# A change to a kernel

A Trainium2 kernel in raw Bass. Each change is traced through the code before it is run; then its result is given, and at the end why.

## The inputs

The reference program's inputs, by name, type and shape:

~~~text
x: float32 [64, 64, 256]
cond_1024: float32 [64, 256]
mask_Bx1x1xS_ff0: float32 [64, 1, 1, 64]
L0_cond_c_attn_w: float32 [256, 768]
L0_cond_c_attn_b: float32 [768]
L0_cond_c_proj_w: float32 [256, 256]
L0_cond_c_proj_b: float32 [256]
L0_cond_uk_w: float32 [256, 256]
L0_cond_uk_b: float32 [256]
L0_cond_uv_w: float32 [256, 256]
L0_cond_uv_b: float32 [256]
L0_attn_Wq: float32 [256, 256]
L0_attn_bq: float32 [256]
L0_attn_Wk: float32 [256, 256]
L0_attn_bk: float32 [256]
L0_attn_Wv: float32 [256, 256]
L0_attn_bv: float32 [256]
L0_attn_gamma: float32 [256]
L0_attn_beta: float32 [256]
L0_cond2_Wx: float32 [256, 1024]
L0_cond2_Wh: float32 [256, 1024]
L0_cond2_b: float32 [1024]
L0_ffn_w_gate: float32 [704, 256]
L0_ffn_w_up: float32 [704, 256]
L0_ffn_w_down: float32 [256, 704]
~~~

## The kernel

This version passes the check below. Parts that the changes do not touch are left out, as marked.

~~~python
from contextlib import ExitStack
import concourse.bass as bass
from concourse import mybir
from concourse.alu_op_type import AluOpType as ALU
F32 = mybir.dt.float32
F16 = mybir.dt.float16
BF16 = mybir.dt.bfloat16
ACT = mybir.ActivationFunctionType
AX = mybir.AxisListType
B = 64
S = 64
D = 256
H = 16
HD = D // H
FF = 704
BLK = 16
P = 128
C = D // P
NT = B * S // P
KEYS = S + 1
# ... lines 21 to 28 left out
W_A = 32.0
# ... lines 30 to 33 left out
SCORE = W_A * W_A * HD ** 0.5
# ... lines 35 to 45 left out
class Tile:
    def __init__(self, loop, b):
        self.loop, self.b, self.parity = loop, b, b % 2
    def number(self):
        return self.b if self.loop is None else self.loop * 2 + self.b
    def pair(self):
        return self.b // 2 if self.loop is None else self.loop + self.b // 2
    def count(self, nth=1, per=1, back=0):
        c = per * (self.b - back) + nth
        return c if self.loop is None else self.loop * (2 * per) + c
    def pair_count(self, back=0):
        c = 16 * (self.b // 2 - back + 1)
        return c if self.loop is None else self.loop * 16 + c
def after(eng, sem, value):
    if isinstance(value, int) and value <= 0:
        return
    eng.wait_ge(sem, value)
def pipeline(eng, depth, step, first=4):
    last = NT - 2
# ... lines 65 to 80 left out
    def __init__(self, sb, name, n, room=None, small=None):
# ... lines 82 to 87 left out
    def round(self, dve, src, n, work, count, magnet_ready, ready_count, steps=range(1, STEPS + 1)):
# ... lines 89 to 109 left out
def program(nc, ctx, inp, out):
    (x, cond, mask, attn_w, attn_b, proj_w, proj_b, uk_w, uk_b, uv_w, uv_b, wq, bq, wk, bk, wv, bv,
     gamma, beta, lstm_wx, lstm_wh, lstm_b, w_gate, w_up, w_down, x_columns) = inp
    def sb(name, shape, dt=F32):
        return ctx.enter_context(nc.sbuf_tensor(name, shape, dt))
    def sem(name):
        return ctx.enter_context(nc.semaphore(name))
    pair01 = ctx.enter_context(nc.psum_tensor("bank01", [P, 2 * 512], F32))
    bank2 = ctx.enter_context(nc.psum_tensor("bank2", [P, 512], F32))
    bank = [pair01[:, 0:512], pair01[:, 512:1024], bank2[:, :]]
# ... lines 120 to 123 left out
    o_ps = [bank[4 + e][:, 0:2 * (HD + 1) * (H // 2)].rearrange("p (h m n) -> p h m n", m=2, n=HD + 1) for e in range(2)]
    o_wide = wide[:, 512:1536].rearrange("p (e n) -> p e n", e=2)
# ... lines 126 to 133 stand in the diff
    x1_steps = x1_dram.rearrange("(b s) d -> s b d", s=S)
# ... lines 135 to 140 stand in the diff
    head_col = sb("head_col", [P, P // HD])
    causal = sb("causal", [P, KEYS])
    ones_bf = sb("ones_bf", [96, P], BF16)
# ... lines 144 to 151 left out
    bias_bf = {"attn": bias_rows[:, 0:3 * D], "proj": bias_rows[:, 3 * D:4 * D], "kv2": bias_rows[:, 4 * D:6 * D],
               "lstm": sb("lstm_b_bf", [96, 2, 4, P], BF16)}
    attn16 = sb("attn16", [P, 2, C, 3 * D], F16)
# ... lines 155 to 165 left out
    kimg16 = sb("kimg16", [B, H, 4, HD], F16)
    vimg_rows = sb("vimg_rows", [B, H, HD + 1])
    kimgT = sb("kimgT", [P, H // 2, B], F16)
# ... lines 169 to 183 stand in the diff
    pT = sb("pT", [P, H, P], F16)
    o_rec = sb("o_rec", [P, H])
    o_sum = sb("o_sum", [P, H, HD])
    o_rows = sb("o_rows", [P, H, HD])
    onT16 = sb("onT16", [P, 2, D], F16)
# ... lines 189 to 200 left out
    var_eps = sb("var_eps", [P, 1])
# ... lines 202 to 210 stand in the diff
    cell = sb("cell", [P, 2 * B])
# ... lines 212 to 230 left out
    fp4_w = {k: Fp4(sb, f"w_{k}", FFC * D, (ffn_room[:, FFC * D * i:FFC * D * (i + 1)],
                                            hqT16[:, :, :, :].rearrange("p a k n -> p (a k n)").bitcast(BF16)))
# ... lines 233 to 239 stand in the diff
        rstd_ready z_ready zg_ready xb_ready x1_ready x1_hi x1_lo x1T_in x1_stored
        gates_ps sig_if sig_o tanh_g i_g cell_ready tanh_c h_ready h_hi h_lo
        hT_ps magnet_w magnet_x magnet_h up_sb quant_x xq_ready xq_ps xqT_hi xqT_lo gate_ps up_ps gate_sig_ready gate_done hid_ready
        quant_h hq_ready hq_ps hqT_hi hqT_lo down_ps out_ready""".split()
# ... lines 244 to 250 stand in the diff
    x1_loaded = [sem(f"x1_loaded{i}") for i in range(2)]
    out_stored = [sem(f"out_stored{i}") for i in range(2)]
    w_loaded = {k: sem(f"w_loaded_{k}") for k in ("img_b",) +
                ("attn", "proj", "wx", "wh", "wq", "wk", "wv", "uk", "uv", "gate", "up", "down", "small", "cond", "bias_cols",
# ... lines 255 to 327 left out
    parts3 = ((0, 0), (0, 1), (1, 0))
    def mask_count(t):
        c = 32 * (t.b // 2 + 1)
        return c if t.loop is None else t.loop * 32 + c
    def hold(eng, sem, value, passed):
        if isinstance(value, int) and value <= 0:
            return
        eng.wait_ge(sem, value)
        eng.sem_inc(s[passed], 1)
    def halves(t, e):
        return t[:, 8 * e:8 * e + 8].rearrange("p (r s) n -> p s r n", s=2)
# ... lines 339 to 344 stand in the diff
        return t.rearrange("p (c e b) -> p e c b", c=C, e=2)
# ... lines 346 to 348 left out
    def _(sp):
# ... lines 350 to 363 left out
        sp.dma_start(img_b[:, 0:D], uk_b.partition_broadcast(B)).then_inc(w_loaded["img_b"], 16)
        sp.dma_start(img_b[:, D:2 * D], uv_b.partition_broadcast(B)).then_inc(w_loaded["img_b"], 16)
        sp.wait_ge(s["bias_work"], 8)
        at = 0
        for name, n, row in BIASES:
# ... lines 369 to 375 stand in the diff
                     allow_slow_non_contiguous=True).then_inc(small, 16)
        sp.wait_ge(s["bias_stored"], 16 * len(BIASES))
        for i in range(3):
            sp.dma_start(bias_rows[32 * i:32 * i + 1, :], bias_dram[i:i + 1, 0:6 * D]).then_inc(w_loaded["bias"], 16)
# ... lines 380 to 386 stand in the diff
            sp.dma_start(raw("wh", C, G4), rows(lstm_wh)).then_inc(w_loaded["wh"], 16)
# ... lines 388 to 392 left out
        def probs_turn(t, e):
            hold(sp, s["p_lo"], t.count(e + 1, 2), "sp_passed")
            hold(sp, s["pv_ps"], t.count(e + 1, 2, back=1), "sp_passed")
            r = slice(8 * e, 8 * e + 8)
            sp.dma_start_transpose(pT[:, r, :], p16[:, r].rearrange("p h i k -> p (h i k)")).then_inc(pT_in[e], 16)
# ... lines 398 to 437 stand in the diff
            _, _, _, t = tiles
            if t:
                q = t.parity
                after(sp, s["out_ready"], t.count(back=2))
                if t.loop is None and t.b == 0:
                    sp.wait_ge(s["ffn_done"], len(ffn_plan))
                for e in range(2):
                    sp.dma_start(x1_res[64 * e:64 * e + 64, q, :], x1_steps[t.number() * 2 + e]).then_inc(x1_loaded[q], 16)
                after(sp, s["out_ready"], t.count())
                for e in range(2):
                    sp.dma_start(out_steps[t.number() * 2 + e], out_rows[64 * e:64 * e + 64, q, :]).then_inc(out_stored[q], 16)
        pipeline(sp, 4, step, first=6)
        for q in range(2):
            sp.wait_ge(out_stored[q], 16 * NT)
    @block.gpsimd
    def _(pool):
# ... lines 454 to 470 left out
        pool.affine_select(out=c, in_=c, compare_op=ALU.is_ge, fill=MASK_OUT * SCORE, base=0,
                           pattern=[[-1, S]], channel_multiplier=1).then_inc(s["ident_zero"], 1)
# ... lines 473 to 478 left out
        def shift(t, e):
            r = slice(8 * e, 8 * e + 8)
            pool.wait_ge(s["max_ready"], t.count(e + 1, 2))
            pool.tensor_tensor(prob[:, r, :], prob[:, r, :], row_max[:, r, None].to_broadcast([P, 8, KEYS]),
                               ALU.subtract).then_inc(s["shifted"], 1)
        def probs_lo(t, e):
            r = slice(8 * e, 8 * e + 8)
            pool.wait_ge(s["p_hi"], t.count(e + 1, 2))
            pool.tensor_tensor(p16[:, r, 1, :], prob[:, r, 0:S], p16[:, r, 0, :], ALU.subtract).then_inc(s["p_lo"], 1)
# ... lines 488 to 526 stand in the diff
                    pool.wait_ge(s["quant_w"], Fp4.STEPS * (f + 1))
                    pool.tensor_tensor(blocks(fp4_w[k].value, n), blocks(fp4_w[k].value, n), spread(fp4_w[k].scale, n),
                                       ALU.mult).then_inc(s["scaled_w"], 1)
                pool.wait_ge(s["ctx_div"], t4.count())
# ... lines 531 to 540 stand in the diff
                pool.tensor_tensor(rstd[:, :], var_eps[:, :], neg_half[:, :], ALU.pow).then_inc(s["rstd_ready"], 1)
        pipeline(pool, 5, step, first=10)
        def step(tiles):
            _, t2, _, t4 = tiles
            if t4:
                pool.wait_ge(s["quant_h"], t4.count(Fp4.STEPS, Fp4.STEPS))
                after(pool, s["hq_ps"], t4.count(back=1))
                pool.tensor_tensor(blocks(hq, FF), blocks(fp4_h.value, FF), spread(fp4_h.scale, FF),
                                   ALU.mult).then_inc(s["hq_ready"], 1)
            if t2:
                pool.wait_ge(s["quant_x"], t2.count(Fp4.STEPS, Fp4.STEPS))
                after(pool, s["xq_ps"], t2.count(back=1))
                pool.tensor_tensor(blocks(xq, D), blocks(fp4_x.value, D), spread(fp4_x.scale, D),
                                   ALU.mult).then_inc(s["xq_ready"], 1)
        pipeline(pool, 4, step)
    @block.tensor
    def _(pe):
# ... lines 558 to 585 left out
        def product(dst, lhs, rhs, first):
            for c in range(C):
                for a, b in parts3:
                    last = pe.matmul(dst, lhs(a, c), rhs(b, c), start=first and c == 0 and a == b,
                                     stop=c == C - 1 and (a, b) == parts3[-1], skip_group_check=True)
# ... lines 591 to 627 stand in the diff
            pe.wait_ge(pT_in[e], t.count(per=16, nth=16))
            if e == 0:
                pe.wait_ge(s["v_lo"], t.count())
                after(pe, s["o_norm"], t.count(back=1))
            for side in range(2):
                for r in range(4):
                    for b in range(2):
                        q = slice(64 * b, 64 * b + 64)
                        last = pe.matmul(o_ps[e][q, 2 * r + side, :, :], pT[:, 8 * e + 4 * side + r, q],
                                         v16[:, t.parity, b, :, 8 * e + 2 * r + side, 0:HD + 1], start=True, stop=True,
                                         skip_group_check=True)
            last.then_inc(s["pv_ps"], 1)
# ... lines 640 to 644 left out
        def project(t):
            pe.wait_ge(s["onT_lo"], t.count())
            bias(bank[6][:, 0:D], "proj", 0, D)
            product(bank[6][:, 0:D], lambda a, c: onT16[:, a, P * c:P * c + P], lambda b, c: proj16[:, b, c, :],
                    False).then_inc(s["y_ps"], 1)
        def linear_q(t):
            pe.wait_ge(s["yT_lo"], t.count())
            after(pe, s["ctx_div"], t.count(back=1))
            for m in range(C):
                last = product(bank[7][:, D + P * m:D + P * m + P], lambda a, c: lin16[:, a, c, P * m:P * m + P],
                               lambda b, c: yT16[:, b, P * c:P * c + P], True)
            last.then_inc(s["q2_ps"], 1)
# ... lines 657 to 660 left out
        def outer(t):
# ... lines 662 to 678 left out
        def ffn_transpose(t4, place):
            for i in ffn_units(t4, place):
                if i == 0:
                    pe.wait_ge(s["scaled_w"], len(FP4_JOBS))
                    pe.wait_ge(s["o_norm"], NT)
                if i >= len(FFN_BANKS):
                    pe.wait_ge(s["ffn_done"], i - len(FFN_BANKS) + 1)
                for dst, src in ffn_plan[i][0](bank[FFN_BANKS[i % len(FFN_BANKS)]]):
                    p = src.shape[0]
                    last = pe.transpose(dst, src, ident[0:p, 0:p])
                last.then_inc(s["ffn_ps"], 1)
        def half_cols(w, a, c, h):
            return w[:, a, c, :].rearrange("p (j h u) -> p h j u", j=4, h=2)[:, h]
        def lstm_bias(t, e):
            after(pe, s["h_lo"], t.count(e, 2))
            for h in range(2):
                pe.matmul(bank[e][B * h:B * h + B, :], ones_bf[:, 0:B], bias_bf["lstm"][:, h, :, :], start=True, stop=False,
                          skip_group_check=True)
# ... lines 697 to 704 left out
        def lstm_state(t, e):
            for done, parts in (("h_hi", ((0, 0), (0, 1))), ("h_lo", ((1, 0),))):
                pe.wait_ge(s[done], t.count(e + 1, 2))
                for c in range(C):
                    for m, a in parts:
                        for h in range(2):
                            last = pe.matmul(bank[e][B * h:B * h + B, :], h16[:, m, c, :], half_cols(wh16, a, c, h),
                                             start=False, stop=True, skip_group_check=True)
# ... lines 713 to 754 stand in the diff
            lstm_products(t, e)
        def gate_up(t, part):
# ... lines 757 to 764 left out
            if part:
                last.then_inc(s["up_ps" if part == 2 else "gate_ps"], 1)
        def h_transpose(t, e):
            pe.wait_ge(s["h_ready"], t.count(e + 1, 2))
            pe.transpose(bank[e][:, 0:P], h_rows[:, t.parity, e, :], ident[:, :]).then_inc(s["hT_ps"], 1)
# ... lines 770 to 816 left out
    def _(act):
# ... lines 818 to 830 left out
        def chore(t, place):
# ... lines 832 to 840 stand in the diff
                after(act, s[free], t.count(back=1))
            act.copy(dst, src).then_inc(s[done], 1)
        def exp(t, e):
            act.wait_ge(s["shifted"], t.count(e + 1, 2))
            r = slice(8 * e, 8 * e + 8)
            act.activation(prob[:, r, :], prob[:, r, :], ACT.Exp, scale=1.0 / SCORE).then_inc(s["probs"], 1)
        def probs_hi(t, e):
# ... lines 848 to 850 left out
            act.copy(p16[:, r, 0, :], prob[:, r, 0:S]).then_inc(s["p_hi"], 1)
        def ffn_hi(t4, *places):
            for i in [i for place in places for i in ffn_units(t4, place)]:
                act.wait_ge(s["ffn_ps"], i + 1)
                _, ps, dst, _, factor = ffn_plan[i]
# ... lines 856 to 865 stand in the diff
# ... lines 866 to 868 left out
# ... lines 869 to 874 stand in the diff
                act.activation(k2[:, :], bank[6][:, 0:D], ACT.Relu, scale=1.0 / W_L).then_inc(s["k2_sb"], 1)
                act.activation(v2[:, :, 0:P], bank[6][:, D:2 * D].rearrange("p (c n) -> p c n", c=C), ACT.Copy,
# ... lines 877 to 905 stand in the diff
                after(act, s["resid"], t3.count(back=1))
# ... lines 907 to 912 stand in the diff
        x_hi(Tile(None, 0))
# ... lines 914 to 925 left out
        def lstm_hi(t, e):
            act.wait_ge(s["hT_ps"], t.count(e + 1, 2))
            act.copy(h16[:, 0, :, :].rearrange("p c b -> p (c b)"), bank[e][:, 0:P]).then_inc(s["h_hi"], 1)
        def step(tiles):
# ... lines 930 to 953 left out
            if t2:
                act.wait_ge(s["xq_ps"], t2.count())
                after(act, s["up_ps"], t2.count(back=1))
                act.copy(by_chunk(xqT16[:, 0, :]), by_half(bank[2][:, D:2 * D])).then_inc(s["xqT_hi"], 1)
# ... lines 958 to 961 left out
    def _(dve):
# ... lines 963 to 967 left out
# ... lines 968 to 974 stand in the diff
# ... lines 975 to 982 left out
        def image_rows():
# ... lines 984 to 987 left out
            dve.tensor_tensor(img_rows[:, :], bank[7][0:B, :], img_b[:, :], ALU.add).then_inc(work, 1)
            dve.wait_ge(work, 2)
            dve.tensor_scalar(kimg16[:, :, 0, :], rows_of(0), W_A, None, ALU.mult)
            dve.tensor_scalar(kimg16[:, :, 2, :], rows_of(0), W_A, None, ALU.mult).then_inc(work, 1)
            dve.tensor_scalar(vimg_rows[:, :, 0:HD], rows_of(1), W_A, None, ALU.mult).then_inc(work, 1)
            dve.wait_ge(work, 4)
            dve.scalar_tensor_tensor(out=kimg16[:, :, 1, :], in0=rows_of(0), scalar=W_A, in1=kimg16[:, :, 0, :],
                                     op0=ALU.mult, op1=ALU.subtract).then_inc(work, 1)
# ... lines 996 to 998 left out
            dve.tensor_tensor(h16[:, 1, :, :], condT[:, :, :], h16[:, 0, :, :], ALU.subtract).then_inc(s["h_lo"], 1)
# ... lines 1000 to 1031 left out
        dve.tensor_copy(causal[S:P, :], causal[0:S, :]).then_inc(s["v16_zero"], 1)
# ... lines 1033 to 1052 left out
        def chore(t, half):
            if t and t.loop is None:
                for do in chores.get((t.b, half), []):
                    do()
        def lo(t, dst, src, high, ready, done):
# ... lines 1058 to 1076 stand in the diff
            after(dve, s["shifted"], t.count(e + 1, 2, back=1))
            dve.tensor_reduce(row_max[:, 8 * e:8 * e + 8], prob[:, 8 * e:8 * e + 8, :], AX.X, ALU.max)\
                .then_inc(s["max_ready"], 1)
        def ffn_lo(t4, place):
            for i in ffn_units(t4, place):
                dve.wait_ge(s["ffn_hi"], i + 1)
                _, ps, high, dst, factor = ffn_plan[i]
                lo_part(dve, dst, ps(bank[FFN_BANKS[i % len(FFN_BANKS)]]), factor, high).then_inc(s["ffn_done"], 1)
# ... lines 1085 to 1117 stand in the diff
                    ps = bank[7 - b][:, 0:C * (P + 2)].rearrange("p (m n) -> p m n", m=C)
                    dve.tensor_tensor(kv_bd[:, b, :, 0:P], ps[:, :, 0:P], head_mask[:, None, :].to_broadcast([P, C, P]), ALU.mult)
# ... lines 1120 to 1135 stand in the diff
                    .then_inc(s["den_ready"], 1)
                dve.wait_ge(s["den_ready"], t4.count())
                dve.reciprocal(den_rec[:, :], den[:, :]).then_inc(s["den_inv"], 1)
                dve.wait_ge(s["den_inv"], t4.count())
                after(dve, s["resid"], t4.count(back=1))
                for m in range(C):
                    r = den_rec[:, 8 * m:8 * m + 8, None].to_broadcast([P, 8, HD])
# ... lines 1143 to 1155 stand in the diff
                dve.wait_ge(s["stats_ready"], t4.count())
                after(dve, s["var_ready"], t4.count(back=1))
            if t3:
                lo(t3, yT16[:, 1, :], bank[6][:, D:2 * D], yT16[:, 0, :], "yT_hi", "yT_lo")
# ... lines 1160 to 1169 stand in the diff
            chore(t1, 1)
        x_lo(Tile(None, 0))
        pipeline(dve, 5, step, first=10)
        dve.memset(hq[:, FF:], 0.0)
        def lstm_cell(t, e):
# ... lines 1175 to 1178 left out
            dve.tensor_tensor(ig[:, :], sig[:, 0:2 * B], tan_g[:, :], ALU.mult).then_inc(s["i_g"], 1)
            dve.wait_ge(s["i_g"], n)
            dve.tensor_tensor(cell[:, :], fc[:, :], ig[:, :], ALU.add).then_inc(s["cell_ready"], 1)
        def lstm_h(t, e):
# ... lines 1183 to 1185 left out
            dve.tensor_tensor(h_rows[:, t.parity, e, :], sig[:, 4 * B:6 * B], tan_c[e], ALU.mult).then_inc(s["h_ready"], 1)
        def lstm_lo(t, e):
            dve.wait_ge(s["h_hi"], t.count(e + 2, 2))
            dve.tensor_tensor(h16[:, 1, :, :].rearrange("p c b -> p (c b)"), bank[e][:, 0:P],
                              h16[:, 0, :, :].rearrange("p c b -> p (c b)"), ALU.subtract).then_inc(s["h_lo"], 1)
# ... lines 1191 to 1202 left out
        def step(tiles):
            t1, t2, t3, t4, t5 = tiles
# ... lines 1205 to 1266 left out
~~~

## The check

Each version is built for the chip and then run in the instruction-level simulator with its race detector on. The run must end, and the outputs must be finite and agree with the reference within bounds. A version can fail by a data race, a semaphore race, a deadlock, NaN or inf, wrong values, a read of memory that it has not written, or a refusal by the build. The simulator fills memory that was never written with NaN and refuses most reads of bytes that still belong to an earlier tile.

## Change 1, to the kernel above

~~~diff
--- before.py
+++ after.py
@@ -126,8 +126,8 @@
     o_part = lambda m, n: o_wide[:, :, 0:2 * (HD + 1) * (H // 2)].rearrange("p e (h m n) -> p e h m n", m=2, n=HD + 1)[:, :, :, m, 0:n]
     o_total = o_wide[:, :, 0:2 * (HD + 1) * (H // 2)].rearrange("p e (h m n) -> p e h m n", m=2, n=HD + 1)[:, :, :, 0, HD]
     by_bank = lambda t: t.rearrange("p (e h) d -> p e h d", e=2)
-    x_tiles = x.rearrange("b s d -> (b s) d").rearrange("(n p) d -> n p d", p=P)
-    x_cols_tiles = x_columns.rearrange("(c p) (n r) -> n p c r", p=P, r=P)
+    x_cols_pairs = x_columns.rearrange("(c p) (n r) -> n p c r", p=P, r=2 * P)
+    x_pairs = x.rearrange("b s d -> (b s) d").rearrange("(n j p) d -> n p j d", j=2, p=P)
     mask_sides = mask.rearrange("(n e) u v s -> e n (u v s)", e=2)
     x1_dram = nc.dram_tensor("x1_rows", (B * S, D), F32, kind="Internal").ap()
     x1_tiles = x1_dram.rearrange("(n p) d -> n p d", p=P)
@@ -135,6 +135,7 @@
     out_steps = out.rearrange("b s d -> s b d")
     bias_dram = nc.dram_tensor("bias_rows", (3, 3 * D + 3 * D + G4), BF16, kind="Internal").ap()
     vimg_dram = nc.dram_tensor("image_values", (B, H * (HD + 1)), F32, kind="Internal").ap()
+    vimg_sides = vimg_dram.rearrange("(n e) c -> e n c", e=2)
     ident = sb("ident", [P, P])
     ident16 = sb("ident16", [P, P], F16)
     head_mask = sb("head_mask", [P, P])
@@ -169,15 +170,14 @@
     gamma_sb = sb("gamma_sb", [P, D])
     beta_sb = sb("beta_sb", [P, D])
     bq_sb = sb("bq_sb", [P, C])
-    x_in = sb("x_in", [P, C, P])
-    xT16 = sb("xT16", [P, 2, D], F16)
+    x_in = sb("x_in", [P, C, 2 * P])
+    xT16 = sb("xT16", [P, 2, 2, D], F16)
     qk16 = sb("qk16", [P, 2 * H, 4, HD], F16)
     qkT = sb("qkT", [P, 2, H, QK_RUN], F16)
     v16 = sb("v16", [P, 2, 2, 2, H, SLOT], F16)
     vimg_in = sb("vimg_in", [P, 2, H, HD + 1])
-    o_img = sb("o_img", [P, H, HD + 1])
-    mask_in = sb("mask_in", [P, NT, S])
-    add_mask = sb("add_mask", [P, KEYS])
+    o_img = sb("o_img", [P, 2, H, HD + 1])
+    add_mask = sb("add_mask", [P, NT, KEYS])
     prob = sb("prob", [P, H, KEYS])
     row_max = sb("row_max", [P, H])
     p16 = sb("p16", [P, H, 2, S], F16)
@@ -202,9 +202,9 @@
     rstd = sb("rstd", [P, 1])
     z_rows = sb("z_rows", [P, D])
     zg_rows = sb("zg_rows", [P, D])
-    x_res = sb("x_res", [P, D])
+    x_res = sb("x_res", [P, 2, D])
     xb_rows = sb("xb_rows", [P, D])
-    x1_rows = sb("x1_rows_sb", [P, D])
+    x1_rows = sb("x1_rows_sb", [P, 2, D])
     x1_split = sb("x1_split", [P, 2, D], F16)
     sig = sb("sig", [P, 6 * B])
     tan_g = sb("tan_g", [P, 2 * B])
@@ -233,7 +233,7 @@
              for i, k in enumerate(FP4_JOBS)}
     names = """ident_zero v16_zero consts_pool consts_dve w_ps w_hi w_done bias_work bias_stored split_hi scaled_w ffn_ps ffn_hi ffn_done
         cond_ps img_ps img_work kimg_ps vimg_ready vimg_stored setup_done quant_w
-        xT_hi xT_lo qk_ps qkv_ps qk_hi qk_split v_hi v_lo kimg_in
+        xT_hi xT_lo qk_ps qkv_ps qk_hi qk_again qk_split v_hi v_lo kimg_in
         mask_ready scores_ps masked max_ready shifted probs p_hi p_lo img_part pv_ps sp_passed pe_passed
         o_copied o_seeded o_sums o_added o_norm onT_ps onT_hi onT_lo y_ps y_sb yT_ps yT_hi yT_lo q2_ps q2_sb kv2_ps k2_sb v2_sb
         kv_ps kv_masked ctx_ps den_ready den_inv ctx_div resid stats_ready mean_ready var_ready
@@ -244,7 +244,7 @@
     s = {name: sem(name) for name in names}
     x_loaded = sem("x_loaded")
     mask_loaded = sem("mask_loaded")
-    vimg_loaded = [sem(f"vimg_loaded{i}") for i in range(2)]
+    vimg_loaded = sem("vimg_loaded")
     xres_loaded = sem("xres_loaded")
     qkT_in = sem("qkT_in")
     pT_in = [sem(f"pT_in{e}") for e in range(2)]
@@ -339,6 +339,10 @@
     def out_count(t):
         c = 32 * (t.b // 2)
         return c if t.loop is None else t.loop * 32 + c
+    def x_of(t):
+        return x_in[:, :, P * t.parity:P * t.parity + P]
+    def x_part(t, part):
+        return xT16[:, t.parity, part, :].rearrange("p (c r) -> p c r", c=C)
     def lo_part(dve, dst, src, factor, high):
         return dve.scalar_tensor_tensor(out=dst, in0=src, scalar=factor, in1=high, op0=ALU.mult, op1=ALU.subtract)
     def by_chunk(t):
@@ -369,7 +373,7 @@
             sp.dma_start(bias_dram[:, row:row + P * n].rearrange("i (p c) -> p i c", c=n),
                          bias_part[:, :, at:at + n], allow_slow_non_contiguous=True).then_inc(s["bias_stored"], 16)
             at += n
-        sp.dma_start(x_in[:, :, :], x_cols_tiles[0]).then_inc(x_loaded, 16)
+        sp.dma_start(x_in[:, :, :], x_cols_pairs[0]).then_inc(x_loaded, 16)
         sp.dma_start(gamma_sb[:, :], gamma.partition_broadcast(P)).then_inc(small, 16)
         sp.dma_start(beta_sb[:, :], beta.partition_broadcast(P)).then_inc(small, 16)
         sp.dma_start(bq_sb[:, :], bq.rearrange("(c p) -> p c", p=P),
@@ -380,7 +384,7 @@
             sp.dma_start(bias_bf["lstm"][32 * i:32 * i + 1, :, :, :],
                          bias_dram[i:i + 1, 6 * D:].rearrange("o (j h u) -> o h j u", j=4, h=2)).then_inc(w_loaded["bias"], 16)
         for b in range(2):
-            sp.dma_start(mask_in[64 * b:64 * b + 64, :, :], mask_sides[b].partition_broadcast(S)).then_inc(mask_loaded, 16)
+            sp.dma_start(add_mask[64 * b:64 * b + 64, :, 0:S], mask_sides[b].partition_broadcast(S)).then_inc(mask_loaded, 16)
         def late_loads():
             sp.dma_start(raw("down", C, FF), rows(w_down)).then_inc(w_loaded["down"], 16)
             sp.dma_start(raw("wx", C, G4), rows(lstm_wx)).then_inc(w_loaded["wx"], 16)
@@ -398,40 +402,38 @@
         def step(tiles):
             t1, t2, t3, _, t5 = tiles
             if t1:
-                q = t1.parity
-                if t1.loop is not None or t1.b < NT - 1:
-                    sp.wait_ge(s["xT_lo"], t1.count())
-                    sp.dma_start(x_in[:, :, :], x_cols_tiles[t1.number() + 1]).then_inc(x_loaded, 16)
+                hold(sp, s["qk_again"], t1.count(), "sp_passed")
+                hold(sp, s["qk_split"], t1.count(), "sp_passed")
+                hold(sp, s["scores_ps"], t1.count(2, 2, back=1), "sp_passed")
+                for b in range(2):
+                    r = slice(64 * b, 64 * b + 64)
+                    sp.dma_start_transpose(qkT[:, b, :, 0:S], qk16[r].rearrange("p h s d -> p (h s d)")).then_inc(qkT_in, 16)
+            if t2:
+                probs_turn(t2, 0)
+                probs_turn(t2, 1)
+            if t1:
                 if t1.loop is None and t1.b == 0:
                     sp.wait_ge(s["vimg_ready"], 1)
                     sp.dma_start(vimg_dram, vimg_rows[:, :, :].rearrange("b h c -> b (h c)")).then_inc(s["vimg_stored"], 16)
                     sp.wait_ge(s["vimg_stored"], 16)
-                hold(sp, s["img_part"], t1.count(2, 2, back=2), "sp_passed")
-                for b in range(2):
-                    row = vimg_dram[t1.number() * 2 + b]
-                    sp.dma_start(vimg_in[64 * b:64 * b + 64, q].rearrange("p h c -> p (h c)"), row.partition_broadcast(S))\
-                        .then_inc(vimg_loaded[q], 16)
+                if t1.parity == 0:
+                    hold(sp, s["img_part"], t1.count(2, 2, back=1), "sp_passed")
+                    for b in range(2):
+                        sp.dma_start(vimg_in[64 * b:64 * b + 64, :].rearrange("p j h c -> p j (h c)"),
+                                     vimg_sides[b][bass.ds(t1.number(), 2)].partition_broadcast(S)).then_inc(vimg_loaded, 16)
                 if t1.loop is None and t1.b == 0:
                     late_loads()
-            if t2:
-                probs_turn(t2, 0)
-            if t1:
-                hold(sp, s["qk_split"], t1.count(2, 2), "sp_passed")
-                hold(sp, s["scores_ps"], t1.count(2, 2, back=1), "sp_passed")
-                for b in range(2):
-                    r = slice(64 * b, 64 * b + 64)
-                    sp.dma_start_transpose(qkT[:, b, :, 0:S], qk16[r].rearrange("p h s d -> p (h s d)")).then_inc(qkT_in, 16)
-            if t2:
-                probs_turn(t2, 1)
-            if t3:
-                after(sp, s["xb_ready"], t3.count(back=1))
-                sp.dma_start(x_res[:, :], x_tiles[t3.number()]).then_inc(xres_loaded, 16)
             if t5:
-                sp.wait_ge(s["x1_ready"], t5.count())
-                sp.dma_start(x1_tiles[t5.number()], x1_rows[:, :]).then_inc(s["x1_stored"], 16)
                 hold(sp, s["x1_lo"], t5.count(), "sp_passed")
                 sp.dma_start_transpose(x1T_all[:, :, :, bass.ds(t5.number() * 2, 2), :].rearrange("p i c b s -> p (i c) (b s)"),
                                        x1_split[:, :, :].rearrange("p i d -> p (i d)")).then_inc(s["x1T_in"], 16)
+                sp.dma_start(x1_tiles[t5.number()], x1_rows[:, t5.parity, :]).then_inc(s["x1_stored"], 16)
+            if t1 and t1.parity == 0 and (t1.loop is not None or t1.b < NT - 2):
+                sp.wait_ge(s["xT_lo"], t1.count(2))
+                sp.dma_start(x_in[:, :, :], x_cols_pairs[t1.pair() + 1]).then_inc(x_loaded, 16)
+            if t3 and t3.parity == 0:
+                after(sp, s["xb_ready"], t3.count(back=1))
+                sp.dma_start(x_res[:, :, :], x_pairs[t3.pair()]).then_inc(xres_loaded, 16)
         pipeline(sp, 5, step, first=10)
         sp.wait_ge(s["x1_stored"], 16 * NT)
         def step(tiles):
@@ -488,39 +490,39 @@
         def image_part(t, e):
             pool.wait_ge(s["probs"], t.count(e + 1, 2))
             if e == 0:
-                pool.wait_ge(vimg_loaded[t.parity], mask_count(t))
-                after(pool, s["o_seeded"], t.count(back=1))
+                pool.wait_ge(vimg_loaded, mask_count(t))
+                after(pool, s["o_seeded"], t.count(back=2))
             weight = prob[:, 8 * e:8 * e + 8, S:KEYS].rearrange("p (s r) k -> p s r k", s=2)
-            pool.tensor_tensor(halves(o_img, e), halves(vimg_in[:, t.parity], e), weight.to_broadcast([P, 2, 4, HD + 1]),
+            pool.tensor_tensor(halves(o_img[:, t.parity], e), halves(vimg_in[:, t.parity], e), weight.to_broadcast([P, 2, 4, HD + 1]),
                                ALU.mult).then_inc(s["img_part"], 1)
         def step(tiles):
             t1, t2, _, t4, t5 = tiles
             if t2:
                 shift(t2, 0)
-                shift(t2, 1)
-                image_part(t2, 0)
-                probs_lo(t2, 0)
             if t5:
                 pool.wait_ge(s["z_ready"], t5.count())
                 pool.tensor_tensor(zg_rows[:, :], z_rows[:, :], gamma_sb[:, :], ALU.mult).then_inc(s["zg_ready"], 1)
             if t2:
-                image_part(t2, 1)
-                probs_lo(t2, 1)
+                image_part(t2, 0)
             if t5:
                 pool.wait_ge(s["zg_ready"], t5.count())
                 pool.wait_ge(s["xb_ready"], t5.count())
-                after(pool, s["x1_stored"], t5.count(per=16, nth=16, back=1))
-                after(pool, s["x1_lo"], t5.count(back=1))
-                pool.tensor_tensor(x1_rows[:, :], zg_rows[:, :], xb_rows[:, :], ALU.add).then_inc(s["x1_ready"], 1)
-            if t4:
-                pool.wait_ge(xres_loaded, t4.count(per=16, nth=16))
-                after(pool, s["x1_ready"], t4.count(back=1))
-                pool.tensor_tensor(xb_rows[:, :], x_res[:, :], beta_sb[:, :], ALU.add).then_inc(s["xb_ready"], 1)
+                after(pool, s["x1_stored"], t5.count(per=16, nth=16, back=2))
+                after(pool, s["x1_lo"], t5.count(back=2))
+                pool.tensor_tensor(x1_rows[:, t5.parity, :], zg_rows[:, :], xb_rows[:, :], ALU.add).then_inc(s["x1_ready"], 1)
+            if t2:
+                shift(t2, 1)
+                probs_lo(t2, 0)
+                image_part(t2, 1)
+                probs_lo(t2, 1)
             if t1:
                 after(pool, s["scores_ps"], t1.count(2, 2, back=1))
                 pool.tensor_copy(qkT[:, :, H // 2:H, S:KEYS].rearrange("p b g o -> p g (b o)"),
                                  kimgT[:, :, bass.ds(t1.number() * 2, 2)]).then_inc(s["kimg_in"], 1)
             if t4:
+                pool.wait_ge(xres_loaded, t4.pair_count())
+                after(pool, s["x1_ready"], t4.count(back=1))
+                pool.tensor_tensor(xb_rows[:, :], x_res[:, t4.parity, :], beta_sb[:, :], ALU.add).then_inc(s["xb_ready"], 1)
                 if t4.loop is None and t4.b in SCALE_AT:
                     k = SCALE_AT[t4.b]
                     f, n = FP4_JOBS.index(k), N_FP4[k]
@@ -531,10 +533,6 @@
                 pool.wait_ge(s["y_sb"], t4.count())
                 after(pool, s["z_ready"], t4.count(back=1))
                 pool.tensor_tensor(res_rows[:, :], ctx_rows[:, :], y_rows[:, :], ALU.add).then_inc(s["resid"], 1)
-            if t5:
-                pool.wait_ge(s["x1_hi"], t5.count())
-                pool.tensor_tensor(x1_split[:, 1, :], x1_rows[:, :], x1_split[:, 0, :], ALU.subtract).then_inc(s["x1_lo"], 1)
-            if t4:
                 pool.wait_ge(s["mean_ready"], t4.count())
                 pool.tensor_tensor(var_eps[:, :], mean_var[:, 1:2], eps_ln[:, :], ALU.add).then_inc(s["var_ready"], 1)
                 pool.wait_ge(s["var_ready"], t4.count())
@@ -591,37 +589,40 @@
             return last
         def bias(dst, name, lo, hi):
             pe.matmul(dst, ones_bf[:, :], bias_bf[name][:, lo:hi], start=True, stop=False, skip_group_check=True)
-        def qkv(t):
+        def qk(t):
             pe.wait_ge(s["xT_lo"], t.count())
             if t.loop is None and t.b == 0:
                 pe.wait_ge(s["consts_pool"], 2)
                 pe.wait_ge(w_loaded["bias"], 16 * 6)
                 pe.wait_ge(s["setup_done"], 1)
-            after(pe, s["masked"], t.count(2, 2, back=1))
+            after(pe, s["qk_again"], t.count(back=1))
+            after(pe, s["qk_split"], t.count(back=1))
             bias(bank[2], "attn", 0, 2 * D)
-            product(bank[2], lambda a, c: xT16[:, a, P * c:P * c + P], lambda b, c: attn16[:, b, c, 0:2 * D], False)\
+            product(bank[2], lambda a, c: xT16[:, t.parity, a, P * c:P * c + P], lambda b, c: attn16[:, b, c, 0:2 * D], False)\
                 .then_inc(s["qk_ps"], 1)
-            row = bias_bf["attn"][:, None, 2 * D:3 * D].to_broadcast([96, 2, D])
-            pe.matmul(bank[3], ones_bf[:, :], row, start=True, stop=False, skip_group_check=True)
-            for h in range(2):
-                for c in range(C):
-                    for a, b in parts3:
-                        for copy in range(2):
-                            last = pe.matmul(bank[3][64 * copy:64 * copy + 64, D * h:D * h + D],
-                                             xT16[:, a, P * c + 64 * h:P * c + 64 * h + 64], attn16[:, b, c, 2 * D:3 * D],
-                                             start=False, stop=True, skip_group_check=True)
-            last.then_inc(s["qkv_ps"], 1)
+        def v_twice(t, h):
+            if h == 0:
+                after(pe, s["v_lo"], t.count(back=1))
+                row = bias_bf["attn"][:, None, 2 * D:3 * D].to_broadcast([96, 2, D])
+                pe.matmul(bank[3], ones_bf[:, :], row, start=True, stop=False, skip_group_check=True)
+            for c in range(C):
+                for a, b in parts3:
+                    for copy in range(2):
+                        last = pe.matmul(bank[3][64 * copy:64 * copy + 64, D * h:D * h + D],
+                                         xT16[:, t.parity, a, P * c + 64 * h:P * c + 64 * h + 64], attn16[:, b, c, 2 * D:3 * D],
+                                         start=False, stop=True, skip_group_check=True)
+            if h == 1:
+                last.then_inc(s["qkv_ps"], 1)
         def scores(t, e):
             if e == 0:
                 hold(pe, qkT_in, t.count(per=32, nth=32), "pe_passed")
                 hold(pe, s["kimg_in"], t.count(), "pe_passed")
-            else:
-                hold(pe, s["v_lo"], t.count(), "pe_passed")
+            hold(pe, s["masked"], t.count(e, 2), "pe_passed")
             for g in range(4):
                 for b in range(2):
                     for side in range(2):
                         r, q = slice(64 * side, 64 * side + 64), slice(64 * b, 64 * b + 64)
-                        last = pe.matmul(bank[2 * e + side][q, KEYS * g:KEYS * g + KEYS], qkT[r, b, 4 * e + g, 0:S],
+                        last = pe.matmul(bank[side][q, KEYS * g:KEYS * g + KEYS], qkT[r, b, 4 * e + g, 0:S],
                                          qkT[r, b, H // 2 + 4 * e + g, 0:KEYS], start=True, stop=True, skip_group_check=True)
             last.then_inc(s["scores_ps"], 1)
         def attend(t, e):
@@ -713,42 +714,45 @@
             return last
         def step(tiles):
             t1, t2, t3, t4, t5 = tiles
+            if t1:
+                qk(t1)
+            if t4:
+                linear_q(t4)
+            if t2:
+                scores(t2, 1)
+            if t3:
+                attend(t3, 0)
+                attend(t3, 1)
             if t4:
                 linear_kv(t4)
             if t1:
-                qkv(t1)
+                v_twice(t1, 0)
             if t4:
                 outer(t4)
-                ffn_transpose(t4, "outer")
             if t3:
                 if t2:
-                    pe.wait_ge(s["masked"], t2.count(1, 2))
+                    pe.wait_ge(s["masked"], t2.count(2, 2))
                 rows_transpose(t3, bank[0], o_rows[:, :, :].rearrange("p h d -> p (h d)"), "o_norm", "onT_ps")
-            ffn_transpose(t4, "heads")
+            ffn_transpose(t4, "outer")
+            if t1:
+                v_twice(t1, 1)
             if t4:
                 linear_out(t4)
-                for place in ("ctx", "mean"):
-                    ffn_transpose(t4, place)
+            for place in ("heads", "ctx"):
+                ffn_transpose(t4, place)
             if t3:
                 after(pe, s["kv_masked"], t3.count(back=1))
                 project(t3)
-            if t2:
-                attend(t2, 0)
+            if t1:
+                scores(t1, 0)
             if t3:
                 rows_transpose(t3, bank[6][:, D:2 * D], y_rows, "y_sb", "yT_ps")
-            if t1:
-                scores(t1, 0)
-            if t2:
-                attend(t2, 1)
-            if t1:
-                scores(t1, 1)
+            ffn_transpose(t4, "mean")
             if t5 and not t4:
                 ffn_transpose(t5, "end")
                 pe.wait_ge(s["ffn_done"], max(i for i in range(len(ffn_plan)) if FFN_BANKS[i % len(FFN_BANKS)] == 0) + 1)
                 lstm_bias(Tile(None, 0), 0)
                 lstm_state(Tile(None, 0), 0)
-            if t3:
-                linear_q(t3)
         pipeline(pe, 5, step, first=10)
         def lstm_input(t, e):
             lstm_bias(t, e)
@@ -832,9 +836,9 @@
             if t and t.loop is None and (t.b, place) in chores:
                 chores[t.b, place]()
         def x_hi(t):
-            act.wait_ge(x_loaded, t.count(per=16, nth=16))
-            after(act, s["qkv_ps"], t.count(back=1))
-            act.copy(xT16[:, 0, :], x_in[:, :, :].rearrange("p c r -> p (c r)")).then_inc(s["xT_hi"], 1)
+            act.wait_ge(x_loaded, t.pair_count())
+            after(act, s["qkv_ps"], t.count(back=2))
+            act.copy(x_part(t, 0), x_of(t)).then_inc(s["xT_hi"], 1)
         def hi(t, dst, src, ready, done, free=None):
             act.wait_ge(s[ready], t.count())
             if free:
@@ -856,10 +860,16 @@
                 act.activation(dst, ps(bank[FFN_BANKS[i % len(FFN_BANKS)]]), ACT.Copy, scale=factor).then_inc(s["ffn_hi"], 1)
         def step(tiles):
             t1, t2, t3, t4, t5 = tiles
-            if t3:
-                after(act, s["o_added"], t3.count(back=1))
-                act.wait_ge(s["pv_ps"], t3.count(2, 2))
-                act.copy(by_bank(o_sum[:, :, :]), o_part(1, HD)).then_inc(s["o_copied"], 1)
+            if t1 and (t1.loop is not None or t1.b < NT - 1):
+                x_hi(Tile(t1.loop, t1.b + 1))
+            if t1:
+                act.wait_ge(s["qk_ps"], t1.count())
+                after(act, qkT_in, t1.count(per=32, nth=32, back=1))
+                heads = bank[2].rearrange("p (h d) -> p h d", d=HD)
+                act.copy(qk16[:, :, 0, :], heads).then_inc(s["qk_hi"], 1)
+                act.copy(qk16[:, 0:H, 1, :], heads[:, 0:H, :])
+                act.copy(qk16[:, H:, 2, :], heads[:, H:, :]).then_inc(s["qk_again"], 1)
+            chore(t1, 0)
             if t4:
                 act.wait_ge(s["q2_ps"], t4.count())
                 after(act, s["ctx_ps"], t4.count(back=1))
@@ -869,6 +879,10 @@
                 last.then_inc(s["q2_sb"], 1)
             if t2:
                 exp(t2, 0)
+            if t3:
+                after(act, s["o_added"], t3.count(back=1))
+                act.wait_ge(s["pv_ps"], t3.count(2, 2))
+                act.copy(by_bank(o_sum[:, :, :]), o_part(1, HD)).then_inc(s["o_copied"], 1)
             if t4:
                 act.wait_ge(s["kv2_ps"], t4.count())
                 after(act, s["kv_ps"], t4.count(back=1))
@@ -877,29 +891,22 @@
                                scale=1.0 / W_L).then_inc(s["v2_sb"], 1)
             if t2:
                 probs_hi(t2, 0)
-            chore(t1, 0)
-            if t1:
-                act.wait_ge(s["qk_ps"], t1.count())
-                after(act, qkT_in, t1.count(per=32, nth=32, back=1))
-                act.copy(qk16[:, :, 0, :], bank[2].rearrange("p (h d) -> p h d", d=HD)).then_inc(s["qk_hi"], 1)
-            if t2:
                 exp(t2, 1)
+            if t3:
+                hi(t3, onT16[:, 0, :], bank[0][:, 0:D], "onT_ps", "onT_hi", "y_ps")
+            ffn_hi(t4, "outer")
+            if t2:
                 probs_hi(t2, 1)
             if t1:
                 act.wait_ge(s["qkv_ps"], t1.count())
                 after(act, s["pv_ps"], t1.count(2, 2, back=2))
                 act.copy(v16[:, t1.parity, :, 0, :, 0:HD], bank[3].rearrange("p (b h d) -> p b h d", b=2, d=HD))\
                     .then_inc(s["v_hi"], 1)
-            ffn_hi(t4, "outer")
-            if t3:
-                hi(t3, onT16[:, 0, :], bank[0][:, 0:D], "onT_ps", "onT_hi", "y_ps")
-            ffn_hi(t4, "heads", "ctx", "mean")
-            if t1 and (t1.loop is not None or t1.b < NT - 1):
-                x_hi(Tile(t1.loop, t1.b + 1))
             if t5:
                 act.wait_ge(s["x1_ready"], t5.count())
                 after(act, s["x1T_in"], t5.count(per=16, nth=16, back=1))
-                act.copy(x1_split[:, 0, :], x1_rows[:, :]).then_inc(s["x1_hi"], 1)
+                act.copy(x1_split[:, 0, :], x1_rows[:, t5.parity, :]).then_inc(s["x1_hi"], 1)
+            ffn_hi(t4, "heads", "ctx")
             chore(t1, 1)
             if t3:
                 act.wait_ge(s["y_ps"], t3.count())
@@ -907,6 +914,7 @@
                 after(act, s["yT_ps"], t3.count(back=1))
                 act.activation(y_rows[:, :], bank[6][:, 0:D], ACT.Copy, scale=1.0 / W_P).then_inc(s["y_sb"], 1)
                 hi(t3, yT16[:, 0, :], bank[6][:, D:2 * D], "yT_ps", "yT_hi", "kv2_ps")
+            ffn_hi(t4, "mean")
             if t5:
                 if not t4:
                     ffn_hi(t5, "end")
@@ -968,7 +976,7 @@
         dve.memset(qk16[:, :, 3, :], 0.0)
         dve.memset(v2[:, :, P:P + 2], 1.0)
         dve.memset(cell[:, :], 0.0)
-        dve.memset(add_mask[:, S:KEYS], 0.0)
+        dve.memset(add_mask[:, :, S:KEYS], 0.0)
         dve.memset(kimg16[:, :, 3, :], 0.0)
         dve.memset(dn16[64:P, :, FFC - 1, :], 0.0)
         dve.memset(v16[:, :, :, :, :, :], 0.0).then_inc(s["v16_zero"], 1)
@@ -1058,19 +1066,19 @@
             dve.wait_ge(s[ready], t.count())
             dve.tensor_tensor(dst, src, high, ALU.subtract).then_inc(s[done], 1)
         def x_lo(t):
-            after(dve, s["qkv_ps"], t.count(back=1))
-            lo(t, xT16[:, 1, :], x_in[:, :, :].rearrange("p c r -> p (c r)"), xT16[:, 0, :], "xT_hi", "xT_lo")
+            after(dve, s["qkv_ps"], t.count(back=2))
+            lo(t, x_part(t, 1), x_of(t), x_part(t, 0), "xT_hi", "xT_lo")
         def masked(t, e):
-            if e == 0:
-                dve.wait_ge(s["mask_ready"], t.count())
+            if e == 0 and t.loop is None and t.b == 0:
+                dve.wait_ge(s["mask_ready"], 1)
             dve.wait_ge(s["scores_ps"], t.count(e + 1, 2))
             after(dve, s["p_lo"], t.count(e + 1, 2, back=1))
             after(dve, s["img_part"], t.count(e + 1, 2, back=1))
             for side in range(2):
                 at = 8 * e + 4 * side
                 last = dve.tensor_tensor(prob[:, at:at + 4, :],
-                                         bank[2 * e + side][:, 0:4 * KEYS].rearrange("p (r k) -> p r k", k=KEYS),
-                                         add_mask[:, None, :].to_broadcast([P, 4, KEYS]), ALU.add)
+                                         bank[side][:, 0:4 * KEYS].rearrange("p (r k) -> p r k", k=KEYS),
+                                         add_mask[:, bass.ds(t.number(), 1), :].to_broadcast([P, 4, KEYS]), ALU.add)
             last.then_inc(s["masked"], 1)
         def maxima(t, e):
             dve.wait_ge(s["masked"], t.count(e + 1, 2))
@@ -1085,33 +1093,38 @@
         def step(tiles):
             t1, t2, t3, t4, t5 = tiles
             ctx_ps = bank[7][:, 0:C * (P + P // HD)].rearrange("p (m n) -> p m n", m=C)
-            if t3:
-                dve.wait_ge(s["o_copied"], t3.count())
-                dve.wait_ge(s["img_part"], t3.count(2, 2))
-                dve.tensor_tensor(o_part(0, HD + 1), o_part(0, HD + 1), by_bank(o_img[:, :, :]), ALU.add)\
-                    .then_inc(s["o_seeded"], 1)
-                dve.wait_ge(s["o_seeded"], t3.count())
-                dve.reciprocal(o_rec[:, :].rearrange("p (e h) -> p e h", e=2), o_total).then_inc(s["o_sums"], 1)
-                dve.tensor_tensor(o_part(0, HD), o_part(0, HD), by_bank(o_sum[:, :, :]), ALU.add).then_inc(s["o_added"], 1)
+            if t2:
+                maxima(t2, 0)
+            if t1 and (t1.loop is not None or t1.b < NT - 1):
+                x_lo(Tile(t1.loop, t1.b + 1))
             if t5:
                 dve.wait_ge(s["rstd_ready"], t5.count())
                 after(dve, s["zg_ready"], t5.count(back=1))
                 dve.tensor_scalar(z_rows[:, :], res_rows[:, :], mean_var[:, 0:1], rstd[:, 0:1], ALU.subtract, ALU.mult)\
                     .then_inc(s["z_ready"], 1)
-            if t3:
+            if t1:
+                dve.wait_ge(s["qk_hi"], t1.count())
+                heads = bank[2].rearrange("p (h d) -> p h d", d=HD)
+                dve.tensor_tensor(qk16[:, 0:H, 2, :], heads[:, 0:H, :], qk16[:, 0:H, 0, :], ALU.subtract)
+                dve.tensor_tensor(qk16[:, H:, 1, :], heads[:, H:, :], qk16[:, H:, 0, :], ALU.subtract)\
+                    .then_inc(s["qk_split"], 1)
+            chore(t1, 0)
+            if t2:
+                masked(t2, 1)
+                maxima(t2, 1)
+            if t3:
+                dve.wait_ge(s["o_copied"], t3.count())
+                dve.wait_ge(s["img_part"], t3.count(2, 2))
+                dve.tensor_tensor(o_part(0, HD + 1), o_part(0, HD + 1), by_bank(o_img[:, t3.parity]), ALU.add)\
+                    .then_inc(s["o_seeded"], 1)
+                dve.wait_ge(s["o_seeded"], t3.count())
+                dve.reciprocal(o_rec[:, :].rearrange("p (e h) -> p e h", e=2), o_total).then_inc(s["o_sums"], 1)
+                dve.tensor_tensor(o_part(0, HD), o_part(0, HD), by_bank(o_sum[:, :, :]), ALU.add).then_inc(s["o_added"], 1)
                 dve.wait_ge(s["o_sums"], t3.count())
                 dve.wait_ge(s["o_added"], t3.count())
                 after(dve, s["onT_ps"], t3.count(back=1))
                 dve.tensor_tensor(by_bank(o_rows[:, :, :]), o_part(0, HD),
                                   by_bank(o_rec[:, :, None].to_broadcast([P, H, HD])), ALU.mult).then_inc(s["o_norm"], 1)
-            chore(t1, 0)
-            if t1:
-                dve.wait_ge(s["qk_hi"], t1.count())
-                heads = bank[2].rearrange("p (h d) -> p h d", d=HD)
-                for h0, lo_at, hi_at in ((0, 2, 1), (H, 1, 2)):
-                    r = slice(h0, h0 + H)
-                    dve.tensor_tensor(qk16[:, r, lo_at, :], heads[:, r, :], qk16[:, r, 0, :], ALU.subtract)
-                    dve.tensor_copy(qk16[:, r, hi_at, :], heads[:, r, :]).then_inc(s["qk_split"], 1)
             if t4:
                 dve.wait_ge(s["kv_ps"], t4.count())
                 for b in range(2):
@@ -1120,16 +1133,9 @@
                     last = dve.tensor_tensor(kv_bd[:, b, :, P:], ps[:, :, P:P + 1].to_broadcast([P, C, P // HD]),
                                              head_col[:, None, :].to_broadcast([P, C, P // HD]), ALU.mult)
                 last.then_inc(s["kv_masked"], 1)
-                ffn_lo(t4, "outer")
             if t3:
                 lo(t3, onT16[:, 1, :], bank[0][:, 0:D], onT16[:, 0, :], "onT_hi", "onT_lo")
-            ffn_lo(t4, "heads")
-            if t1:
-                if t1.loop is None and t1.b == 0:
-                    dve.wait_ge(mask_loaded, 16 * 2)
-                after(dve, s["masked"], t1.count(2, 2, back=1))
-                dve.scalar_tensor_tensor(out=add_mask[:, 0:S], in0=mask_in[:, t1.number(), :], scalar=SCORE,
-                                         in1=causal[:, 0:S], op0=ALU.mult, op1=ALU.add).then_inc(s["mask_ready"], 1)
+            ffn_lo(t4, "outer")
             if t4:
                 dve.wait_ge(s["ctx_ps"], t4.count())
                 dve.tensor_scalar(den[:, :].rearrange("p (m h) -> p m h", m=C), ctx_ps[:, :, P:], EPS_DENOM, None, ALU.max)\
@@ -1143,13 +1149,23 @@
                     last = dve.tensor_tensor(ctx_rows[:, P * m:P * m + P].rearrange("p (h d) -> p h d", d=HD),
                                              ctx_ps[:, m, 0:P].rearrange("p (h d) -> p h d", d=HD), r, ALU.mult)
                 last.then_inc(s["ctx_div"], 1)
-                ffn_lo(t4, "ctx")
+            for place in ("heads", "ctx"):
+                ffn_lo(t4, place)
             if t1:
                 dve.wait_ge(s["v_hi"], t1.count())
                 dve.tensor_tensor(v16[:, t1.parity, :, 1, :, 0:HD], bank[3].rearrange("p (b h d) -> p b h d", b=2, d=HD),
                                   v16[:, t1.parity, :, 0, :, 0:HD], ALU.subtract).then_inc(s["v_lo"], 1)
-            if t1 and (t1.loop is not None or t1.b < NT - 1):
-                x_lo(Tile(t1.loop, t1.b + 1))
+            if t5:
+                dve.wait_ge(s["x1_hi"], t5.count())
+                dve.tensor_tensor(x1_split[:, 1, :], x1_rows[:, t5.parity, :], x1_split[:, 0, :], ALU.subtract)\
+                    .then_inc(s["x1_lo"], 1)
+            if t1:
+                if t1.loop is None and t1.b == 0:
+                    dve.wait_ge(mask_loaded, 16 * 2)
+                    dve.scalar_tensor_tensor(out=add_mask[:, :, 0:S], in0=add_mask[:, :, 0:S], scalar=SCORE,
+                                             in1=causal[:, None, 0:S].to_broadcast([P, NT, S]), op0=ALU.mult, op1=ALU.add)\
+                        .then_inc(s["mask_ready"], 1)
+                masked(t1, 0)
             if t4:
                 dve.wait_ge(s["resid"], t4.count())
                 dve.bn_stats(stats[:, :], res_rows[:, :]).then_inc(s["stats_ready"], 1)
@@ -1160,10 +1176,6 @@
             if t4:
                 dve.bn_aggr(mean_var[:, :], stats[:, :]).then_inc(s["mean_ready"], 1)
                 ffn_lo(t4, "mean")
-            for e in range(2):
-                if t1:
-                    masked(t1, e)
-                    maxima(t1, e)
             if t5:
                 if not t4:
                     ffn_lo(t5, "end")
~~~

### Trace

1. Hunks in order.
- x and vimg views: pair views `x_cols_pairs`, `x_pairs`, `vimg_sides`.
- Tiles: `x_in`, `xT16`, `o_img`, `x_res`, `x1_rows` gain a second slot; `mask_in` goes and `add_mask` becomes [P, NT, KEYS].
- Semaphores: `qk_again` is new, `vimg_loaded` becomes one semaphore, `qk_split` drops to one per tile.
- SP: mask loads land in `add_mask`; the step is reordered; loads run per pair.
- Pool: reordered; `x1_lo` leaves it; x1 waits go to `back=2`.
- PE: `qkv` splits into `qk` (bank 2) and `v_twice` (bank 3); scores use banks 0 and 1 for both halves; `linear_q` moves to t4.
- ACT: `x_hi` moves to the front; the qk copies double.
- DVE: `add_mask` is built once, `masked` is split over two steps, `x1_lo` arrives.

2. Space: `x_in` +1024, `xT16` +1024, `o_img` +1088, `x_res` +1024, `x1_rows` +1024, and masks 8320 − 260 − 8192 = −132. Growth is 5052 bytes per partition. The total cannot be formed, since many allocations are left out.

3. x path. The first `x_loaded` is 16, and `pair_count` for b=0 and b=1 is 16. At t1=0 SP waits `xT_lo` >= 2 and then loads pair 1, so both halves have been read by then. At t1=1 `x_hi(Tile 2)` waits 32. It overwrites `xT16` slot 0 after `qkv_ps` count(back=2) = 1, which tile 0's `v_twice(...,1)` posts after the last read of that slot. At t1=28 pair 15 is loaded; b=30 fails `t1.b < NT - 2`. This path is ordered and in bounds.

4. Masks. The DMA destination [64, 32, 64] matches `mask_sides[b]` broadcast. `mask_loaded` reaches 32 before the in-place `scalar_tensor_tensor`; column S comes from the memset. `masked` on tile 0 waits `mask_ready` 1, and later ones follow on the same DVE queue after that wait. Each element is still mask·SCORE + causal.

5. Image rows. `vimg_sides[b][ds(number,2)]` is rows 2n+b and 2(n+1)+b, the former two rows. Two DMAs give 32 per pair, matching `mask_count`. The next pair is held by `img_part` count(2,2,back=1), so each reader has passed its wait before more increments start. `o_img` slots are freed by `o_seeded` back=2. Clean.

6. qk. ACT makes `qk_hi`, then two more copies ending in `qk_again`. DVE waits only `qk_hi`, then reads bank 2 as well. Does this collide? The Trainium skill's PSUM page says ScalarE and VectorE reading one bank × quadrant together raise `PSUM_COLLISION`, reads against reads included. Nothing printed orders the last two ACT reads against the DVE reads, so this is a chip hazard from tile 0. The bytes are only read and the `qk16` writes are disjoint (q: ACT 0,1 and DVE 2; k: ACT 0,2 and DVE 1). Whether the check counts two reads is not shown. The next `qk` waits both `qk_again` and `qk_split`, so the PE write itself is closed.

7. Banks 0 and 1. `scores(t1,0)` waits `masked` 2b, and `scores(t2,1)` waits 2b+1, so both halves can share. The bank 0 transpose waits `masked` count(2,2), and the next `scores(t1,0)` follows `project(t3)`, which waits `onT_lo`. Bank 3: `v_twice(t,0)` waits `v_lo` back=1, and `qkv_ps` comes only after h=1. FFN banks are in omitted lines; unit 0 waits `o_norm` NT.

8. Cycles. DVE `masked(t1,0)` needs `scores(t1,0)`, which needs `qkT_in` (early ACT and DVE work), `kimg_in` (Pool after `shift(t2,1)`, which needs the earlier DVE `maxima(t2,1)`) and `project(t3)` (earlier `onT_lo`). ACT `kv2_ps` needs PE `linear_kv(t4)`, behind `attend(t3)`, whose `pT_in` was issued the step before. `linear_q(t4)` precedes `linear_kv(t4)`, so `kv2_ps` still covers the `yT16` reads. No cycle shows. ACT and DVE chores now follow the qk work; their bodies are left out, so whether tile 0 needs one is undecided.

9. x_res. The pair load waits `xb_ready` back=1, so both slots have been read; Pool waits `pair_count`. Only one load is outstanding.

10. x1 stores. SP issues `sp.dma_start(x1_tiles[...], x1_rows[:, t5.parity, :]).then_inc(s["x1_stored"], 16)`, preceded by the `x1_lo` hold, which implies `x1_ready` through `x1_hi`. Pool now waits `t5.count(per=16, nth=16, back=2)`: tile 0: −16, tile 1: 0 (both skipped), tile 2: 16, tile 3: 32. Can two stores be outstanding at the wait? Each tile's store is issued in its step. Tile 30's `x1_ready` waits only the stores through 28, so its store can be issued while store 29 is still landing. Tile 31's Pool wait for >= 480 then has 32 possible increments from two DMAs for its last 16.

11. Does another line order store 29 before store 30? SP's step waits, among others, `qk_again`, `qk_split`, `scores_ps`, `p_lo`, `pv_ps`, `img_part`, `x1_lo`, `xT_lo`, `xb_ready`; none waits `x1_stored`. `x1T_in` back=1 covers the transpose, not the store. The DMA page of the Trainium skill says completion is not FIFO per issuing engine, and that two DMAs in flight sharing a semaphore let a wait pass before the earlier one has landed. So the last 16 can be partly store 30's increments, and Pool may then overwrite slot 1 while store 29 still reads it. The former `back=1` waited for every store before the next could be issued. `out_stored` keeps one semaphore per parity for the same two-slot shape; `x1_stored` is a single one. The same holds at 16(b−1) for tile 29.

12. DVE `x1_lo` writes `x1_split[:, 1]` after `x1_hi`, itself after `x1T_in` back=1. Closed.

13. Ranking. Step 11 is a wait that different increments can meet, at tiles 29 and 31. Step 6 occurs earlier but involves two reads, so flagging it is less certain. Space and chores remain unseen. A semaphore race on `x1_stored` is the expected first failure; a pass would need the check to treat the SP stores as completing in order.

Verdict before the run: it fails with a semaphore race (chance of passing: 37 in 100).

### Result

The version failed with a data race.

~~~text
PsumBankConflict: PSUM bank conflict (core 0): DVE READ(bank2) and the earlier Activation READ(bank2) both use PSUM bank 2, partitions 0-31, and nothing orders them: the earlier instruction is Activation instruction #10 and engine DVE is only synchronized with Activation instructions through #8.
Prior Instruction I-7312 : ACT TensorCopy out=[dt.float16@qk16_set+1056:[[2048, 128], [64, 16], [1, 16]]] in=[dt.float32@bank2_set+256:[[512, 128], [1, 256]]]  update:S[qk_again]++1
Current Instruction I-8382 : DVE TensorTensor wait:S[qk_hi]>=1 out=[dt.float16@qk16_set+32:[[2048, 128], [64, 16], [1, 16]]] in=[dt.float32@bank2_set:[[512, 128], [1, 256]], dt.float16@qk16_set:[[2048, 128], [64, 16], [1, 16]]] op=AluOpType.subtract 
~~~

## Trying a fix

Step 6 found this: DVE I-8382, released by `qk_hi`, reads bank2 against Activation #10, I-7312, which posts `qk_again`; DVE is synchronized only through #8. DVE must wait for `qk_again`. Step 11's `x1_stored` overlap remains separately; an SP wait before each store orders its increments.

~~~diff
--- before.py
+++ after.py
@@ -428,4 +428,5 @@
                 sp.dma_start_transpose(x1T_all[:, :, :, bass.ds(t5.number() * 2, 2), :].rearrange("p i c b s -> p (i c) (b s)"),
                                        x1_split[:, :, :].rearrange("p i d -> p (i d)")).then_inc(s["x1T_in"], 16)
+                after(sp, s["x1_stored"], t5.count(per=16, nth=16, back=1))
                 sp.dma_start(x1_tiles[t5.number()], x1_rows[:, t5.parity, :]).then_inc(s["x1_stored"], 16)
             if t1 and t1.parity == 0 and (t1.loop is not None or t1.b < NT - 2):
@@ -1104,5 +1105,5 @@
                     .then_inc(s["z_ready"], 1)
             if t1:
-                dve.wait_ge(s["qk_hi"], t1.count())
+                dve.wait_ge(s["qk_again"], t1.count())
                 heads = bank[2].rearrange("p (h d) -> p h d", d=HD)
                 dve.tensor_tensor(qk16[:, 0:H, 2, :], heads[:, 0:H, :], qk16[:, 0:H, 0, :], ALU.subtract)
~~~

`qk_again` comes from the last of three ACT copies, so the DVE reads follow all ACT reads of bank 2, and the next increment needs `qk_split`. Store b now starts after 16·b increments, so Pool's wait for 16·(b−1) cannot be met by a later store. Neither wait closes a cycle, and no space is added. Left-out FFN waits and chores could still hide a second fault after the reordering. Chance of passing: 77 in 100.

The patched version passed the check.

The pass confirms that waiting for `qk_again` cures the bank conflict; the patched version was not run on a chip. No run tested the `x1_stored` wait alone, so its need is unproven by the check. Given up are the overlap of DVE's subtractions with ACT's repeat copies, and two x1 stores in flight. ACT could instead wait for `qk_hi` and repeat from `qk16[:, :, 0, :]`, and `x1_stored` could be split per parity like `out_stored`.

## Why change 1 failed

The deciding rule is in the message and on the PSUM page of the Trainium skill: two engines must not touch one bank × quadrant unordered, even when both read. Before change 1, ACT read bank 2 once before `qk_hi`, and DVE made the repeat copies in its own queue.

A chip can be harmed too where the reads overlap in time: the page measured `PSUM_COLLISION` on 20 of 20 executes, with readers mostly getting wrong data.

The trace in hindsight. Step 6 found the pair and the rule, then discounted them: "Whether the check counts two reads is not shown". Step 13 therefore ranked it "less certain" and wrongly expected a semaphore race on `x1_stored` as the first failure. The PSUM page that step 6 cites includes reads against reads, and step 13 itself noted that this pair occurs earlier.

The second fault, steps 10 and 11, holds at tiles 29 and 31: with `back=2` on a single `x1_stored`, increments of two stores can fill one count. No run shows it: the failure reported is the bank conflict, and the patched version already holds each store until the earlier ones have landed.

The sums in step 2 and the counts in steps 3, 5, 7 and 10 stand.

To carry over. When a copy out of a PSUM bank moves to another engine, list every access that each engine makes to that bank in the same 32-partition quadrants, and check that the wait covers the last one, counting unordered reads by two engines as a conflict.
